# Per-buffer completion semaphores for the embedding gathers, with the transpose waits recounted

A Trainium2 kernel in raw Bass, reviewed for correctness before it was run.

## The reference

~~~python
import numpy as np
import jax
import jax.numpy as jnp
def _softmax(x, axis=-1):
    return jax.nn.softmax(x, axis=axis)
def _gelu(x):
    return jax.nn.gelu(x, approximate=True)
def _silu(x):
    return jax.nn.silu(x)
def _sigmoid(x):
    return jax.nn.sigmoid(x)
def _layernorm(x, axis=-1, eps=1e-05):
    m = jnp.mean(x, axis=axis, keepdims=True)
    v = jnp.var(x, axis=axis, keepdims=True)
    return (x - m) / jnp.sqrt(v + eps)
def _scatter_add(tgt, idx, src, axis=0):
    return tgt.at[idx].add(src)
def _segment_sum(src, seg, n):
    return jax.ops.segment_sum(src, seg, n)
kernel_name = 'mk_dlrm_tower_d1_rec_r8_d8b130'
def setup_inputs(seed: int=0):
    np.random.seed(seed)
    _w = jnp.asarray
    def _rec_inputs():
        import jax
        import jax.numpy as jnp
        _tk = jax.random.key(seed)
        dense_ctx = jax.random.normal(jax.random.fold_in(_tk, 190), (1024, 16), jnp.float32)
        ids = jnp.stack([jax.random.randint(jax.random.fold_in(_tk, 200 + f), (1024,), 0, v, jnp.int32) for f, v in enumerate([125000, 1250, 1000, 1000, 1000, 125000, 12500, 1250, 1250, 1000, 125000, 12500, 125000, 1000, 12500, 1000, 1250, 1000, 125000, 1250, 1000, 1000, 1250, 1250])], axis=1)
        tbl_0 = 0.05 * jax.random.normal(jax.random.fold_in(_tk, 500 + 0), (125000, 16), jnp.float32)
        tbl_1 = 0.05 * jax.random.normal(jax.random.fold_in(_tk, 500 + 1), (1250, 16), jnp.float32)
        tbl_2 = 0.05 * jax.random.normal(jax.random.fold_in(_tk, 500 + 2), (1000, 16), jnp.float32)
        tbl_3 = 0.05 * jax.random.normal(jax.random.fold_in(_tk, 500 + 3), (1000, 16), jnp.float32)
        tbl_4 = 0.05 * jax.random.normal(jax.random.fold_in(_tk, 500 + 4), (1000, 16), jnp.float32)
        tbl_5 = 0.05 * jax.random.normal(jax.random.fold_in(_tk, 500 + 5), (125000, 16), jnp.float32)
        tbl_6 = 0.05 * jax.random.normal(jax.random.fold_in(_tk, 500 + 6), (12500, 16), jnp.float32)
        tbl_7 = 0.05 * jax.random.normal(jax.random.fold_in(_tk, 500 + 7), (1250, 16), jnp.float32)
        tbl_8 = 0.05 * jax.random.normal(jax.random.fold_in(_tk, 500 + 8), (1250, 16), jnp.float32)
        tbl_9 = 0.05 * jax.random.normal(jax.random.fold_in(_tk, 500 + 9), (1000, 16), jnp.float32)
        tbl_10 = 0.05 * jax.random.normal(jax.random.fold_in(_tk, 500 + 10), (125000, 16), jnp.float32)
        tbl_11 = 0.05 * jax.random.normal(jax.random.fold_in(_tk, 500 + 11), (12500, 16), jnp.float32)
        tbl_12 = 0.05 * jax.random.normal(jax.random.fold_in(_tk, 500 + 12), (125000, 16), jnp.float32)
        tbl_13 = 0.05 * jax.random.normal(jax.random.fold_in(_tk, 500 + 13), (1000, 16), jnp.float32)
        tbl_14 = 0.05 * jax.random.normal(jax.random.fold_in(_tk, 500 + 14), (12500, 16), jnp.float32)
        tbl_15 = 0.05 * jax.random.normal(jax.random.fold_in(_tk, 500 + 15), (1000, 16), jnp.float32)
        tbl_16 = 0.05 * jax.random.normal(jax.random.fold_in(_tk, 500 + 16), (1250, 16), jnp.float32)
        tbl_17 = 0.05 * jax.random.normal(jax.random.fold_in(_tk, 500 + 17), (1000, 16), jnp.float32)
        tbl_18 = 0.05 * jax.random.normal(jax.random.fold_in(_tk, 500 + 18), (125000, 16), jnp.float32)
        tbl_19 = 0.05 * jax.random.normal(jax.random.fold_in(_tk, 500 + 19), (1250, 16), jnp.float32)
        tbl_20 = 0.05 * jax.random.normal(jax.random.fold_in(_tk, 500 + 20), (1000, 16), jnp.float32)
        tbl_21 = 0.05 * jax.random.normal(jax.random.fold_in(_tk, 500 + 21), (1000, 16), jnp.float32)
        tbl_22 = 0.05 * jax.random.normal(jax.random.fold_in(_tk, 500 + 22), (1250, 16), jnp.float32)
        tbl_23 = 0.05 * jax.random.normal(jax.random.fold_in(_tk, 500 + 23), (1250, 16), jnp.float32)
        _rk = jax.random.fold_in(_tk, 7)
        W_top1 = 0.0693375 * jax.random.normal(jax.random.fold_in(_tk, 801), (208, 512), jnp.float32)
        W_top2 = 0.0441942 * jax.random.normal(jax.random.fold_in(_tk, 802), (512, 256), jnp.float32)
        W_top3 = 0.0625 * jax.random.normal(jax.random.fold_in(_tk, 803), (256, 1), jnp.float32)
        b_top1 = jnp.zeros((512,), jnp.float32)
        b_top2 = jnp.zeros((256,), jnp.float32)
        return (dense_ctx, ids, tbl_0, tbl_1, tbl_2, tbl_3, tbl_4, tbl_5, tbl_6, tbl_7, tbl_8, tbl_9, tbl_10, tbl_11, tbl_12, tbl_13, tbl_14, tbl_15, tbl_16, tbl_17, tbl_18, tbl_19, tbl_20, tbl_21, tbl_22, tbl_23, W_top1, b_top1, W_top2, b_top2, W_top3)
    dense_ctx, ids, tbl_0, tbl_1, tbl_2, tbl_3, tbl_4, tbl_5, tbl_6, tbl_7, tbl_8, tbl_9, tbl_10, tbl_11, tbl_12, tbl_13, tbl_14, tbl_15, tbl_16, tbl_17, tbl_18, tbl_19, tbl_20, tbl_21, tbl_22, tbl_23, W_top1, b_top1, W_top2, b_top2, W_top3 = _rec_inputs()
    def _L0_rec_setup():
        import jax, jax.numpy as jnp
        import numpy as np
        B, F, D = (512, 24, 16)
        LAYER_SIZES = [64, 64, 64]
        def _cin_forward(X0, Ws):
            F_ = X0.shape[1]
            Xk = X0
            outs = []
            for W in Ws:
                H_prev = Xk.shape[1]
                Wr = W.reshape(F_, H_prev, W.shape[1])
                Xk = jnp.einsum('bfd,bhd,fho->bod', X0, Xk, Wr)
                outs.append(Xk.sum(axis=2))
            return jnp.concatenate(outs, axis=1)
        key = jax.random.key(seed)
        k0, k1, k2, k3 = jax.random.split(key, 4)
        X0 = jax.random.normal(k0, (B, F, D), dtype=jnp.float32)
        prev = F
        Ws = []
        for k, h in zip((k1, k2, k3), LAYER_SIZES):
            Ws.append(jax.random.normal(k, (prev * F, h), dtype=jnp.float32) * 0.01)
            prev = h
        return {'X0': X0, 'W0': Ws[0], 'W1': Ws[1], 'W2': Ws[2]}
    _L0_rec_all = _L0_rec_setup()
    _L0_rec_in = {k: v for k, v in _L0_rec_all.items() if k in ('W0', 'W1', 'W2')}
    del _L0_rec_all
    return {'dense_ctx': dense_ctx, 'ids': ids, 'tbl_0': tbl_0, 'tbl_1': tbl_1, 'tbl_2': tbl_2, 'tbl_3': tbl_3, 'tbl_4': tbl_4, 'tbl_5': tbl_5, 'tbl_6': tbl_6, 'tbl_7': tbl_7, 'tbl_8': tbl_8, 'tbl_9': tbl_9, 'tbl_10': tbl_10, 'tbl_11': tbl_11, 'tbl_12': tbl_12, 'tbl_13': tbl_13, 'tbl_14': tbl_14, 'tbl_15': tbl_15, 'tbl_16': tbl_16, 'tbl_17': tbl_17, 'tbl_18': tbl_18, 'tbl_19': tbl_19, 'tbl_20': tbl_20, 'tbl_21': tbl_21, 'tbl_22': tbl_22, 'tbl_23': tbl_23, 'W_top1': W_top1, 'b_top1': b_top1, 'W_top2': W_top2, 'b_top2': b_top2, 'W_top3': W_top3, 'L0_rec_W0': _L0_rec_in['W0'], 'L0_rec_W1': _L0_rec_in['W1'], 'L0_rec_W2': _L0_rec_in['W2']}
def reference(dense_ctx, ids, tbl_0, tbl_1, tbl_2, tbl_3, tbl_4, tbl_5, tbl_6, tbl_7, tbl_8, tbl_9, tbl_10, tbl_11, tbl_12, tbl_13, tbl_14, tbl_15, tbl_16, tbl_17, tbl_18, tbl_19, tbl_20, tbl_21, tbl_22, tbl_23, W_top1, b_top1, W_top2, b_top2, W_top3, L0_rec_W0, L0_rec_W1, L0_rec_W2):
    import jax
    import jax.numpy as jnp
    def _L0_rec_ref(X0, W0, W1, W2):
        import jax, jax.numpy as jnp
        import numpy as np
        B, F, D = (512, 24, 16)
        LAYER_SIZES = [64, 64, 64]
        def _cin_forward(X0, Ws):
            F_ = X0.shape[1]
            Xk = X0
            outs = []
            for W in Ws:
                H_prev = Xk.shape[1]
                Wr = W.reshape(F_, H_prev, W.shape[1])
                Xk = jnp.einsum('bfd,bhd,fho->bod', X0, Xk, Wr)
                outs.append(Xk.sum(axis=2))
            return jnp.concatenate(outs, axis=1)
        return _cin_forward(X0, (W0, W1, W2))
    e = jnp.stack([tbl_0[ids[:, 0]], tbl_1[ids[:, 1]], tbl_2[ids[:, 2]], tbl_3[ids[:, 3]], tbl_4[ids[:, 4]], tbl_5[ids[:, 5]], tbl_6[ids[:, 6]], tbl_7[ids[:, 7]], tbl_8[ids[:, 8]], tbl_9[ids[:, 9]], tbl_10[ids[:, 10]], tbl_11[ids[:, 11]], tbl_12[ids[:, 12]], tbl_13[ids[:, 13]], tbl_14[ids[:, 14]], tbl_15[ids[:, 15]], tbl_16[ids[:, 16]], tbl_17[ids[:, 17]], tbl_18[ids[:, 18]], tbl_19[ids[:, 19]], tbl_20[ids[:, 20]], tbl_21[ids[:, 21]], tbl_22[ids[:, 22]], tbl_23[ids[:, 23]]], axis=1)
    z = _L0_rec_ref(e, L0_rec_W0, L0_rec_W1, L0_rec_W2)
    z = z.reshape(z.shape[0], -1)
    h = jnp.concatenate([z, dense_ctx], axis=1)
    h = jnp.maximum(h @ W_top1 + b_top1, 0.0)
    h = jnp.maximum(h @ W_top2 + b_top2, 0.0)
    y = h @ W_top3
    return y
_drawn_inputs = setup_inputs
def setup_inputs(seed=0):
    import zlib
    import numpy as np
    out = dict(_drawn_inputs(seed))
    spreads = {'b_top1': (0.0, 0.1), 'b_top2': (0.0, 0.1)}
    factors = {'tbl_0': 8.0,
     'tbl_1': 8.0,
     'tbl_2': 8.0,
     'tbl_3': 8.0,
     'tbl_4': 8.0,
     'tbl_5': 8.0,
     'tbl_6': 8.0,
     'tbl_7': 8.0,
     'tbl_8': 8.0,
     'tbl_9': 8.0,
     'tbl_10': 8.0,
     'tbl_11': 8.0,
     'tbl_12': 8.0,
     'tbl_13': 8.0,
     'tbl_14': 8.0,
     'tbl_15': 8.0,
     'tbl_16': 8.0,
     'tbl_17': 8.0,
     'tbl_18': 8.0,
     'tbl_19': 8.0,
     'tbl_20': 8.0,
     'tbl_21': 8.0,
     'tbl_22': 8.0,
     'tbl_23': 8.0,
     'L0_rec_W0': 8.0,
     'L0_rec_W1': 8.0,
     'L0_rec_W2': 8.0}
    for name, (base, spread) in spreads.items():
        noise = np.random.default_rng([zlib.crc32(name.encode()), seed]).standard_normal(out[name].shape)
        drawn = base * np.exp(spread * noise) if base else spread * noise
        out[name] = jnp.asarray(drawn.astype(out[name].dtype))
    for name, factor in factors.items():
        out[name] = (out[name] * factor).astype(out[name].dtype)
    return out
~~~

## The kernel before

This version failed with a semaphore race:

~~~text
SemaphoreRace: PE (I-1953) waits for semaphore $106 gathered0 >= 128, which can be met by Pool (I-56) (incremented it to 16), Pool (I-59) (incremented it to 32), Pool (I-62) (incremented it to 48), Pool (I-65) (incremented it to 64), Pool (I-68) (incremented it to 80), Pool (I-71) (incremented it to 96), Pool (I-74) (incremented it to 112), Pool (I-77) (incremented it to 128) and also by Pool (I-80) (incremented it to 144), Pool (I-83) (incremented it to 160), Pool (I-86) (incremented it to 176), Pool (I-89) (incremented it to 192), Pool (I-92) (incremented it to 208), Pool (I-95) (incremented it to 224), Pool (I-98) (incremented it to 240), Pool (I-101) (incremented it to 256): on hardware the wait may pass after either.
~~~

~~~python
from contextlib import ExitStack
import concourse.bass as bass
from concourse import mybir
F32 = mybir.dt.float32
ALU = mybir.AluOpType
ACT = mybir.ActivationFunctionType
AX = mybir.AxisListType
BATCH, F, D, H, DENSE = 1024, 24, 16, 64, 16
M1, M2 = 512, 256
TILE_ROWS = 128
TILES = BATCH // TILE_ROWS
UNITS = 2 * TILES
W = 4
GROUPS = UNITS // W
ROWS_U = TILE_ROWS // 2
COLS = ROWS_U * D
HALF = COLS // 2
RB = 8
KB = HALF // 128
FR, HR = 8, 16
NI, NJ = F // FR, H // HR
NP2 = NI * NJ
J3 = F // 2 + 1
ROWS_Q = KB * RB
GQ = W * ROWS_Q
GROWS = 2 * GQ
QUARTERS = 4
SHIFT = ROWS_U // QUARTERS
PAD = SHIFT * (QUARTERS - 1)
SETS = 2
ZR = 5
AS = 3
WARM = (20, 40, 10, 8, 40)
X0_STORES = 16 * 3
PER_SLOT = NI + NP2
def diag_block(k):
    return QUARTERS * (k % 2) + k // 2
def made_x1(u, i):
    return i + 1 if u == 0 else NI + PER_SLOT * (u - 1) + i + 1
def made_x2(u, n):
    return NI + PER_SLOT * u + (NI if u + 1 < UNITS else 0) + n + 1
def uses(u):
    return u // 2 + 1
def cin_tower(nc, dense_t, ids, tables, small_ids, small_tables, small_rows, chunks, w0a, w0b, w1, w2, wt1, bt1, wt2, bt2, wt3, ident, mask, out):
    x0_dram = nc.dram_tensor("x0_scratch", [TILES, 2, F + FR, COLS], F32, kind="Internal").ap()
    CR = small_tables.shape[0]
    HOT = [(k, c) for k in range(SETS) for c in range(chunks[k])]
    ctx = ExitStack()
    with ctx:
        def sb(name, shape, dt=F32):
            return ctx.enter_context(nc.sbuf_tensor(name, shape, dt))
        def bank(name):
            return ctx.enter_context(nc.psum_tensor(name, [128, 512], F32))
        def sem(name):
            return ctx.enter_context(nc.semaphore(name))
        ids_sb = sb("ids_sb", [128, TILES * F], mybir.dt.int32)
        id_sb = sb("id_sb", [128, 128])
        mask_sb = sb("mask_sb", [128, RB])
        w0_sb = sb("w0_sb", [128, NI, H])
        w0m_sb = sb("w0m_sb", [128, NI, H])
        w0s_sb = sb("w0s_sb", [128, NI, H])
        w1_sb = sb("w1_sb", [128, NI, NJ, H])
        w2_sb = sb("w2_sb", [128, F // 2, H])
        wt1a_sb = sb("wt1a_sb", [H + DENSE, M1])
        wt1b_sb = sb("wt1b_sb", [2 * H, M1])
        wt2_sb = sb("wt2_sb", [128, M1 // 128, M2])
        wt3_sb = sb("wt3_sb", [128, M2 // 128])
        bt1_sb = sb("bt1_sb", [128, M1 // 128])
        bt2_sb = sb("bt2_sb", [128, M2 // 128])
        small_sb = sb("small_sb", [CR, len(HOT), FR, D])
        small_rows_sb = sb("small_rows_sb", [CR, max(chunks)])
        small_ids_sb = [sb(f"small_ids_sb{k}", [CR, FR * TILE_ROWS], mybir.dt.int32) for k in range(SETS)]
        x0_small = [[sb(f"x0_small{k}{g}", [D, FR // 4, TILE_ROWS]) for g in range(4)] for k in range(SETS)]
        x0_rows = [sb(f"x0_rows{p}", [128, F * D]) for p in range(2)]
        x0_cols = sb("x0_cols", [128, NI, TILE_ROWS])
        x0_shift = [sb(f"x0_shift{e}", [128, PAD + COLS]) for e in range(2)]
        x0_blocks = sb("x0_blocks", [128, 2, 128])
        A = [[sb(f"A{a}{i}", [128, COLS]) for i in range(NI)] for a in range(AS)]
        B = [[sb(f"B{e}{j}", [128, COLS]) for j in range(NJ)] for e in range(2)]
        C = [sb(f"C{i}", [128, COLS]) for i in range(NI)]
        Z = [sb(f"Z{r}", [128, COLS]) for r in range(ZR)]
        x1_sb = [sb(f"x1_sb{e}", [128, HALF]) for e in range(2)]
        x2_sb = sb("x2_sb", [128, HALF])
        x2_rows = sb("x2_rows", [128, KB, 128])
        x0_diag = [sb(f"x0_diag{e}", [128, 2 * KB, 2 * J3, RB]) for e in range(2)]
        G = sb("G", [128, J3, GROWS])
        z1_q = sb("z1_q", [128, BATCH // 2])
        dense_y = sb("dense_y", [2 * DENSE + 1, BATCH])
        dense_sb, y_sb = dense_y[0:DENSE, :], dense_y[2 * DENSE:2 * DENSE + 1, :]
        z1_dense = sb("z1_dense", [H + DENSE, GROWS])
        z23 = sb("z23", [128, GROWS])
        h1 = [sb(f"h1_{m}", [128, GROWS]) for m in range(M1 // 128)]
        h2 = [sb(f"h2_{m}", [128, GROWS]) for m in range(M2 // 128)]
        ps_x2 = [bank(f"ps_x2{e}") for e in range(2)]
        ps_x1 = bank("ps_x1")
        ps_x2r = bank("ps_x2r")
        ps_g = [bank(f"ps_g{q}") for q in range(2)]
        ps_x0 = bank("ps_x0")
        ps_x0r = ps_x0
        ps_tower = bank("ps_tower")
        ps_small = [ps_g, ps_x2]
        ids_in = sem("ids_in")
        small_rows_in = sem("small_rows_in")
        small_in = [sem(f"small_in{k}") for k in range(SETS)]
        small_ids_in = [sem(f"small_ids_in{k}") for k in range(SETS)]
        gathered = [sem(f"gathered{i}") for i in range(NI)]
        ident_in, mask_in, w0_in, w1_in, tower_in = (sem(n) for n in (
            "ident_in", "mask_in", "w0_in", "w1_in", "tower_in"))
        A_in = [[sem(f"A_in{a}{i}") for i in range(NI)] for a in range(AS)]
        B_in = [[sem(f"B_in{e}{j}") for j in range(NJ)] for e in range(2)]
        C_in = [sem(f"C_in{i}") for i in range(NI)]
        x0_shift_in = [sem(f"x0_shift_in{e}") for e in range(2)]
        x0_stored, y_stored = sem("x0_stored"), sem("y_stored")
        part_stored = [sem(f"part_stored{i}") for i in range(NI)]
        small_stored = sem("small_stored")
        x0_turned, hot_used, z_used, x2_turned, x0r_turned, g_summed = (sem(n) for n in (
            "x0_turned", "hot_used", "z_used", "x2_turned", "x0r_turned", "g_summed"))
        z3_summed, h1_summed, h2_summed, y_summed = (sem(n) for n in (
            "z3_summed", "h1_summed", "h2_summed", "y_summed"))
        x0_copied, x1_copied, x2_copied, x2r_copied = (sem(n) for n in (
            "x0_copied", "x1_copied", "x2_copied", "x2r_copied"))
        small_copied = sem("small_copied")
        blocks_ready, diag_ready, g_copied = sem("blocks_ready"), sem("diag_ready"), sem("g_copied")
        z12_ready, z3_ready, h1_ready, h2_ready, y_ready = (sem(n) for n in (
            "z12_ready", "z3_ready", "h1_ready", "h2_ready", "y_ready"))
        z_ready, z1_ready, w0_ready = sem("z_ready"), sem("z1_ready"), sem("w0_ready")
        hot_ready, diag_fixed = sem("hot_ready"), sem("diag_fixed")
        def after(engine, semaphore, count):
            if count > 0:
                engine.wait_ge(semaphore, count)
        def store_small(engine, k, e, stored):
            for g in range(4):
                engine.wait_ge(small_copied, 2 * (4 * k + g + 1))
                v = x0_dram[0:1, e, FR * (k + 1) + g:FR * (k + 2):4, :].rearrange("t f (d b) -> (t d) f b", d=D)
                engine.dma_start(v, x0_small[k][g][:, :, ROWS_U * e:ROWS_U * (e + 1)]).then_inc(stored, 16)
        block = ctx.enter_context(nc.Block())
        @block.gpsimd
        def _(pool):
            pool.dma_start(ids_sb[:, :], ids).then_inc(ids_in, 16)
            pool.wait_ge(ids_in, 16)
            def gather(t, f):
                pool.indirect_dma_start(
                    out=x0_rows[t % 2][:, f * D:(f + 1) * D], out_offset=None, in_=tables[f],
                    in_offset=bass.IndirectOffsetOnAxis(ap=ids_sb[:, t * F + f:t * F + f + 1], axis=0),
                ).then_inc(gathered[f // FR], 16)
            for f in range(FR):
                gather(0, f)
            for t in range(1, TILES):
                after(pool, x0_turned, t - 1)
                for f in range(F):
                    gather(t, f)
        @block.sync
        def _(sp):
            sp.dma_start(id_sb[:, :], ident).then_inc(ident_in, 16)
            sp.dma_start(small_rows_sb[:, :], small_rows).then_inc(small_rows_in, 16)
            for k in range(SETS):
                src = small_ids[k:k + 1, :].to_broadcast([CR, FR * TILE_ROWS])
                sp.dma_start(small_ids_sb[k][:, :], src).then_inc(small_ids_in[k], 16)
                at = slice(sum(chunks[:k]), sum(chunks[:k + 1]))
                sp.dma_start(small_sb[:, at, :, :], small_tables[:, at, :, :]).then_inc(small_in[k], 16)
            sp.dma_start(w0_sb[:, :, :], w0a).then_inc(w0_in, 16)
            sp.dma_start(w0m_sb[:, :, :], w0b).then_inc(w0_in, 16)
            sp.dma_start(mask_sb[:, :], mask).then_inc(mask_in, 16)
            sp.dma_start(w1_sb[:, :, :, :], w1).then_inc(w1_in, 16)
            def load_a(u, i):
                src = x0_dram[u // 2:u // 2 + 1, u % 2, FR * i:FR * (i + 1), :]
                sp.dma_start(A[u % AS][i][:, :], src.to_broadcast([HR, FR, COLS])).then_inc(A_in[u % AS][i], 16)
            def load_c(u, i):
                src = x0_dram[u // 2:u // 2 + 1, u % 2, FR * i:FR * i + HR, :].rearrange("t f c -> (t f) c")
                sp.dma_start(C[i][:, :], src.unsqueeze(1).to_broadcast([HR, FR, COLS])).then_inc(C_in[i], 16)
            def load_b(u, j):
                for q in range(2):
                    src = x1_sb[u % 2][H * q + j:H * (q + 1):NJ, :].unsqueeze(1)
                    sp.dma_start(B[u % 2][j][:, HALF * q:HALF * (q + 1)], src.to_broadcast([HR, FR, HALF]))\
                        .then_inc(B_in[u % 2][j], 16)
            def load_shift(u):
                src = x0_dram[u // 2:u // 2 + 1, u % 2, :, :].rearrange("t f c -> (t f) c")
                for h in range(QUARTERS):
                    at = PAD - SHIFT * h
                    sp.dma_start(x0_shift[u % 2][h:128:QUARTERS, at:at + COLS], src).then_inc(x0_shift_in[u % 2], 16)
            store_small(sp, 0, 1, small_stored)
            sp.wait_ge(part_stored[1], 16 * 4)
            load_a(0, 1)
            sp.wait_ge(part_stored[0], 32)
            load_a(0, 0)
            load_c(0, 0)
            sp.wait_ge(part_stored[2], 16 * 4)
            load_c(0, 1)
            load_a(0, 2)
            load_c(0, 2)
            store_small(sp, 1, 1, small_stored)
            load_a(1, 0)
            sp.wait_ge(small_stored, 16 * 4 * SETS)
            load_a(1, 1)
            load_a(1, 2)
            sp.wait_ge(x1_copied, 1)
            load_b(0, 0)
            for i in range(NI):
                sp.wait_ge(z_ready, made_x1(0, i))
                load_c(1, i)
            for j in range(1, NJ):
                load_b(0, j)
            load_shift(0)
            load_shift(1)
            for dst, src in ((w2_sb[:, :, :], w2), (wt1a_sb[:, :], wt1[0]), (wt1b_sb[:, :], wt1[1]),
                             (wt2_sb[:, :, :], wt2), (wt3_sb[:, :], wt3), (bt1_sb[:, :], bt1),
                             (bt2_sb[:, :], bt2), (dense_sb[:, :], dense_t)):
                sp.dma_start(dst, src).then_inc(tower_in, 16)
            def next_a(u):
                sp.wait_ge(x0_stored, X0_STORES * (u // 2))
                for i in range(NI):
                    if u >= AS:
                        sp.wait_ge(z_ready, made_x2(u - AS, NP2 - NI + i))
                    load_a(u, i)
            def next_b(u):
                sp.wait_ge(x1_copied, u + 1)
                for j in range(NJ):
                    if u >= 2:
                        sp.wait_ge(z_ready, made_x2(u - 2, NI * j + NI - 1))
                    load_b(u, j)
            def next_c(u):
                for i in range(NI):
                    sp.wait_ge(z_ready, made_x1(u - 1, i))
                    load_c(u, i)
            def next_shift(u):
                sp.wait_ge(blocks_ready, u - 1)
                load_shift(u)
            for u in range(UNITS):
                if 0 < u < UNITS - 2:
                    next_a(u + 2)
                if u + 1 < UNITS:
                    next_b(u + 1)
                if u == 0:
                    next_a(2)
                if u + 2 < UNITS:
                    next_c(u + 2)
                    next_shift(u + 2)
            sp.wait_ge(y_ready, GROUPS)
            sp.dma_start(out, y_sb[:, :]).then_inc(y_stored, 16)
            sp.wait_ge(y_stored, 16)
        @block.vector
        def _(dve):
            dve.wait_ge(small_rows_in, 16)
            for n, (k, c) in enumerate(HOT):
                if c == 0:
                    dve.wait_ge(small_ids_in[k], 16)
                if n >= ZR:
                    dve.wait_ge(hot_used, n - ZR + 1)
                nc.vector.tensor_scalar(Z[n % ZR][0:CR, :], small_ids_sb[k][:, :], small_rows_sb[:, c:c + 1],
                                        None, ALU.is_equal).then_inc(hot_ready, 1)
            dve.wait_ge(mask_in, 16)
            for e in range(2):
                for k in range(2 * KB):
                    nc.vector.tensor_copy(x0_diag[e][:, k, F, :], mask_sb[:, :])
                last = nc.vector.memset(x0_diag[e][:, :, F + 1, :], 0.0)
            last.then_inc(diag_fixed, 1)
            dve.wait_ge(w0_in, 32)
            nc.vector.tensor_tensor(w0s_sb[:, :, :], w0_sb[:, :, :], w0m_sb[:, :, :], ALU.add)\
                .then_inc(w0_ready, 1)
            def by_d(x):
                return x[:, :].rearrange("p (d q b) -> p q d b", d=D, q=2)
            def by_q(x):
                return x[:, :].rearrange("p (q d b) -> p q d b", d=D, q=2)
            def cross1(u, i):
                s = made_x1(u, i) - 1
                dve.wait_ge(A_in[u % AS][i], 16 * (u // AS + 1))
                dve.wait_ge(C_in[i], 16 * (u + 1))
                after(dve, z_used, s - ZR + 1)
                nc.vector.tensor_tensor(by_q(Z[s % ZR]), by_d(A[u % AS][i]), by_d(C[i]), ALU.mult)\
                    .then_inc(z_ready, 1)
            def cross2(u, n):
                s, j, i = made_x2(u, n) - 1, n // NI, n % NI
                if i == 0:
                    dve.wait_ge(B_in[u % 2][j], 32 * uses(u))
                after(dve, z_used, s - ZR + 1)
                nc.vector.tensor_tensor(by_q(Z[s % ZR]), by_d(A[u % AS][i]), by_q(B[u % 2][j]), ALU.mult)\
                    .then_inc(z_ready, 1)
            def sum_x1(u):
                dve.wait_ge(x1_copied, u + 1)
                nc.vector.tensor_reduce(
                    z1_q[:, u * ROWS_Q:(u + 1) * ROWS_Q],
                    x1_sb[u % 2][:, :].rearrange("p (d b) -> p b d", d=D), AX.X, ALU.add)\
                    .then_inc(z1_ready, 1)
            dve.wait_ge(hot_used, len(HOT))
            for i in range(NI):
                cross1(0, i)
            sum_x1(0)
            for u in range(UNITS):
                if u + 1 < UNITS:
                    for i in range(NI):
                        cross1(u + 1, i)
                for n in range(NP2):
                    cross2(u, n)
                    if n == 4 and u + 1 < UNITS:
                        sum_x1(u + 1)
        def mm(out, lhsT, rhs, start=True, stop=True):
            return nc.tensor.matmul(out, lhsT, rhs, start=start, stop=stop)
        @block.tensor
        def _(pe):
            def turn_x0_part(t, i):
                pe.wait_ge(gathered[i], 16 * FR * (t + 1 if i == 0 else t))
                return nc.tensor.transpose(ps_x0[:, 128 * i:128 * (i + 1)],
                                           x0_rows[t % 2][:, 128 * i:128 * (i + 1)], id_sb[:, :])
            def turn_x0(t, spread):
                pe.wait_ge(x0_copied, t)
                after(pe, diag_ready, spread)
                for i in range(NI):
                    last = turn_x0_part(t, i)
                last.then_inc(x0_turned, 1)
            def keep_warm(n):
                for _ in range(n):
                    nc.tensor.transpose(ps_tower[:, 0:128], id_sb[:, :], id_sb[:, :])
            def cross1(u, i):
                s = made_x1(u, i) - 1
                if i == 0:
                    after(pe, x1_copied, u)
                pe.wait_ge(z_ready, s + 1)
                for q in range(2):
                    m = mm(ps_x1[H * q:H * (q + 1), :], w0s_sb[:, i, :], Z[s % ZR][:, HALF * q:HALF * (q + 1)],
                           i == 0, i == NI - 1)
                m.then_inc(z_used, 1)
            def cross2(u, n):
                s, j, i = made_x2(u, n) - 1, n // NI, n % NI
                if n == 0:
                    after(pe, x2_copied, u - 1)
                pe.wait_ge(z_ready, s + 1)
                for q in range(2):
                    m = mm(ps_x2[u % 2][H * q:H * (q + 1), :], w1_sb[:, i, j, :], Z[s % ZR][:, HALF * q:HALF * (q + 1)],
                           n == 0, n == NP2 - 1)
                m.then_inc(z_used, 1)
            def turn_x2(u):
                pe.wait_ge(x2_copied, u + 1)
                after(pe, x2r_copied, u)
                for k in range(KB):
                    last = nc.tensor.transpose(ps_x2r[:, 128 * k:128 * (k + 1)],
                                               x2_sb[:, 128 * k:128 * (k + 1)], id_sb[:, :])
                last.then_inc(x2_turned, 1)
            def turn_x0_blocks(u, tiles_turned):
                pe.wait_ge(blocks_ready, u + 1)
                pe.wait_ge(x0_copied, tiles_turned)
                after(pe, diag_ready, u)
                for k in range(2):
                    last = nc.tensor.transpose(ps_x0r[:, 128 * k:128 * (k + 1)], x0_blocks[:, k, :], id_sb[:, :])
                last.then_inc(x0r_turned, 1)
            def sum_g(u, q):
                if q == 0:
                    pe.wait_ge(x2r_copied, u + 1)
                    pe.wait_ge(diag_ready, u + 1)
                after(pe, g_copied, 2 * u - 1 + q)
                for k in range(KB):
                    for par in range(2):
                        last = mm(ps_g[q][H * par:H * (par + 1), J3 * RB * k:J3 * RB * (k + 1)],
                                  x2_rows[:, k, H * q:H * (q + 1)],
                                  x0_diag[u % 2][:, diag_block(KB * q + k), par:2 * J3:2, :])
                last.then_inc(g_summed, 1)
            def sum_z3(g, js=range(F // 2)):
                if js[0] == 0:
                    pe.wait_ge(g_copied, 2 * W * (g + 1))
                    after(pe, y_ready, g)
                for j in js:
                    for q in range(2):
                        last = mm(ps_tower[H * (1 - q):H * (2 - q), 0:GQ], w2_sb[:, j, :],
                                  G[:, j, GQ * q:GQ * (q + 1)], j == 0, j == F // 2 - 1)
                if js[-1] == F // 2 - 1:
                    last.then_inc(z3_summed, 1)
            def sum_h1(g, m, banks=(ps_tower,)):
                if m == 0:
                    pe.wait_ge(z12_ready, 4 * (g + 1))
                    pe.wait_ge(z3_ready, 2 * (g + 1))
                if m >= len(banks):
                    pe.wait_ge(h1_ready, M1 // 128 * g + m + 1 - len(banks))
                ps = banks[m % len(banks)][:, 0:GROWS]
                mm(ps, wt1a_sb[:, 128 * m:128 * (m + 1)], z1_dense[:, :], True, False)
                mm(ps, wt1b_sb[:, 128 * m:128 * (m + 1)], z23[:, :], False, True).then_inc(h1_summed, 1)
            def sum_h2(g, m, banks=(ps_tower,)):
                pe.wait_ge(h1_ready, M1 // 128 * (g + 1))
                if m >= len(banks):
                    pe.wait_ge(h2_ready, M2 // 128 * g + m + 1 - len(banks))
                for k in range(M1 // 128):
                    last = mm(banks[m % len(banks)][:, 0:GROWS], wt2_sb[:, k, 128 * m:128 * (m + 1)],
                              h1[k][:, :], k == 0, k == M1 // 128 - 1)
                last.then_inc(h2_summed, 1)
            def sum_y(g):
                pe.wait_ge(h2_ready, M2 // 128 * (g + 1))
                for k in range(M2 // 128):
                    last = mm(ps_tower[0:1, 0:GROWS], wt3_sb[:, k:k + 1], h2[k][:, :], k == 0, k == M2 // 128 - 1)
                last.then_inc(y_summed, 1)
            def tower(g, w, n):
                if w == 0 and n in (8, 9, 10):
                    at = 4 * (n - 8)
                    sum_z3(g, range(at, at + F // 6))
                if w == 1 and n in (2, 5, 8):
                    sum_h1(g, n // 3)
                if (w, n) == (2, 2):
                    sum_h1(g, 3)
                if (w, n) == (2, 8):
                    sum_h2(g, 0)
                if (w, n) == (3, 2):
                    sum_h2(g, 1)
                if (w, n) == (3, 7):
                    sum_y(g)
            def slot(u):
                g, w = u // W, u % W
                if u == W:
                    pe.wait_ge(tower_in, 16 * 8)
                if u + 1 < UNITS:
                    for i in range(NI):
                        cross1(u + 1, i)
                if u > 0:
                    turn_x2(u - 1)
                for n in range(NP2):
                    cross2(u, n)
                    if n == 2:
                        turn_x0_blocks(u, 1 if u == 0 else min(u // 2 + 2, TILES))
                    if u > 0 and n in (3, 4):
                        sum_g(u - 1, n - 3)
                    if g > 0:
                        tower(g - 1, w, n)
                    if u == 0 and n == 6:
                        turn_x0(1, 1)
                    if u % 2 == 1 and u // 2 + 2 < TILES and n == 6:
                        turn_x0(u // 2 + 2, u + 1)
            pe.wait_ge(ident_in, 16)
            keep_warm(WARM[0])
            for n, (k, c) in enumerate(HOT):
                if c == 0:
                    pe.wait_ge(small_in[k], 16)
                pe.wait_ge(hot_ready, n + 1)
                for f in range(FR):
                    g, half = f % 4, f // 4
                    last = mm(ps_small[k][half][32 * g:32 * g + D, 0:TILE_ROWS], small_sb[:, n, f, :],
                              Z[n % ZR][0:CR, TILE_ROWS * f:TILE_ROWS * (f + 1)], c == 0, c == chunks[k] - 1)
                last.then_inc(hot_used, 1)
                if (k, c) == (1, 2):
                    turn_x0_part(0, 0).then_inc(x0_turned, 1)
            pe.wait_ge(w0_ready, 1)
            keep_warm(WARM[1])
            for i in range(NI):
                cross1(0, i)
                keep_warm(WARM[2 + i])
            pe.wait_ge(w1_in, 16)
            pe.wait_ge(diag_fixed, 1)
            for u in range(UNITS):
                slot(u)
            turn_x2(UNITS - 1)
            for q in range(2):
                sum_g(UNITS - 1, q)
            sum_z3(GROUPS - 1)
            for m in range(M1 // 128):
                sum_h1(GROUPS - 1, m, (ps_tower, ps_x0))
            for m in range(M2 // 128):
                sum_h2(GROUPS - 1, m, (ps_tower, ps_x0))
            sum_y(GROUPS - 1)
        @block.scalar
        def _(act):
            def copy_x0(t):
                act.wait_ge(x0_turned, t + 1)
                after(act, x0_stored, X0_STORES * (t - 1))
                if t == 1:
                    act.wait_ge(part_stored[0], 32)
                nc.scalar.copy(x0_cols[:, :, :].rearrange("p i b -> p (i b)"), ps_x0[:, 0:NI * TILE_ROWS])\
                    .then_inc(x0_copied, 1)
            def store_x0_part(t, i, stored):
                v = x0_dram[t:t + 1, :, FR * i:FR * (i + 1), :].rearrange("t e f (d b) -> (t f d) e b", d=D)
                src = x0_cols[:, i % NI, :].rearrange("p (e b) -> p e b", e=2)
                act.dma_start(v, src).then_inc(stored, 16)
            def store_x0(t):
                act.wait_ge(x0_copied, t + 1)
                for e in range(2):
                    v = x0_dram[t:t + 1, e, 0:F, :].rearrange("t (i f) (d b) -> (t f d) i b", d=D, i=NI)
                    act.dma_start(v, x0_cols[:, :, ROWS_U * e:ROWS_U * (e + 1)]).then_inc(x0_stored, 16)
                store_x0_part(t, NI, x0_stored)
            def order_x0(u):
                act.wait_ge(x0_shift_in[u % 2], 16 * QUARTERS * uses(u))
                after(act, x0r_turned, u)
                nc.scalar.copy(x0_blocks[:, :, :].rearrange("p k (d b) -> p k d b", d=D),
                               x0_shift[u % 2][:, PAD:PAD + COLS].rearrange("p (d c) -> p d c", d=D)[:, :, 0:SHIFT]
                               .rearrange("p d (k b) -> p k d b", k=2))\
                    .then_inc(blocks_ready, 1)
            def copy_x1(u):
                act.wait_ge(z_used, made_x1(u, NI - 1))
                if u >= 2:
                    for j in range(NJ):
                        act.wait_ge(B_in[u % 2][j], 32 * uses(u - 2))
                    act.wait_ge(z1_ready, u - 1)
                nc.scalar.copy(x1_sb[u % 2][:, :], ps_x1[:, :]).then_inc(x1_copied, 1)
            def copy_x2(u):
                act.wait_ge(z_used, made_x2(u, NP2 - 1))
                after(act, x2_turned, u)
                nc.scalar.copy(x2_sb[:, :].rearrange("p (k d b) -> p k d b", d=D, b=RB),
                               ps_x2[u % 2][:, :].rearrange("p (d k b) -> p k d b", d=D, b=RB)).then_inc(x2_copied, 1)
            def copy_x2_rows(u):
                act.wait_ge(x2_turned, u + 1)
                after(act, g_summed, 2 * u)
                nc.scalar.copy(x2_rows[:, :, :].rearrange("p k n -> p (k n)"), ps_x2r[:, :])\
                    .then_inc(x2r_copied, 1)
            def spread_x0(u):
                act.wait_ge(x0r_turned, u + 1)
                after(act, g_summed, 2 * (u - 1))
                for b in range(RB):
                    last = nc.scalar.activation(
                        x0_diag[u % 2][:, :, 0:F, b].rearrange("p (k h) f -> p k h f", k=2),
                        ps_x0r[:, 0:256].rearrange("p (k f h) -> p k h f", k=2, h=QUARTERS)[:, :, :, 0:F],
                        ACT.Copy, scale=mask_sb[:, b:b + 1])
                last.then_inc(diag_ready, 1)
            def copy_g(u, q):
                g, w = u // W, u % W
                act.wait_ge(g_summed, 2 * u + q + 1)
                if w == 0 and q == 0:
                    after(act, z3_summed, g)
                    after(act, z12_ready, 4 * g)
                at = GQ * q + ROWS_Q * w
                nc.scalar.copy(
                    G[:, :, at:at + ROWS_Q].rearrange("p j (k b) -> p k j b", b=RB),
                    ps_g[q][:, 0:KB * J3 * RB].rearrange("p (k j b) -> p k j b", k=KB, j=J3))\
                    .then_inc(g_copied, 1)
            def copy_z12(g):
                act.wait_ge(z1_ready, W * (g + 1))
                act.wait_ge(g_copied, 2 * W * (g + 1))
                after(act, h1_summed, M1 // 128 * g)
                for q in range(2):
                    nc.scalar.copy(z1_dense[0:H, GQ * q:GQ * (q + 1)],
                                   z1_q[H * q:H * (q + 1), GQ * g:GQ * (g + 1)]).then_inc(z12_ready, 1)
                nc.scalar.copy(z1_dense[H:H + DENSE, :], dense_sb[:, GROWS * g:GROWS * (g + 1)])\
                    .then_inc(z12_ready, 1)
                nc.scalar.copy(z23[0:H, :], G[0:H, J3 - 1, :]).then_inc(z12_ready, 1)
            def copy_z3(g):
                act.wait_ge(z3_summed, g + 1)
                for q in range(2):
                    nc.scalar.copy(z23[H:2 * H, GQ * q:GQ * (q + 1)], ps_tower[H * (1 - q):H * (2 - q), 0:GQ])\
                        .then_inc(z3_ready, 1)
            def relu_h1(g, m, banks=(ps_tower,)):
                act.wait_ge(h1_summed, M1 // 128 * g + m + 1)
                if m == 0:
                    after(act, h2_summed, M2 // 128 * g)
                nc.scalar.activation(h1[m][:, :], banks[m % len(banks)][:, 0:GROWS], ACT.Relu, bias=bt1_sb[:, m:m + 1])\
                    .then_inc(h1_ready, 1)
            def relu_h2(g, m, banks=(ps_tower,)):
                act.wait_ge(h2_summed, M2 // 128 * g + m + 1)
                if m == 0:
                    after(act, y_summed, g)
                nc.scalar.activation(h2[m][:, :], banks[m % len(banks)][:, 0:GROWS], ACT.Relu, bias=bt2_sb[:, m:m + 1])\
                    .then_inc(h2_ready, 1)
            def copy_y(g):
                act.wait_ge(y_summed, g + 1)
                nc.scalar.copy(y_sb[:, GROWS * g:GROWS * (g + 1)], ps_tower[0:1, 0:GROWS]).then_inc(y_ready, 1)
            def slot(u):
                g, w = u // W, u % W
                if u == W:
                    act.wait_ge(tower_in, 16 * 8)
                towers = g > 0
                if u > 0:
                    copy_x2(u - 1)
                order_x0(u)
                if u + 1 < UNITS:
                    copy_x1(u + 1)
                if u > 0:
                    copy_x2_rows(u - 1)
                if towers and w == 1:
                    relu_h1(g - 1, 0)
                if towers and w == 2:
                    relu_h1(g - 1, 3)
                if towers and w == 3:
                    relu_h2(g - 1, 1)
                spread_x0(u)
                if u > 0:
                    for q in range(2):
                        copy_g(u - 1, q)
                if towers and w == 0:
                    copy_z12(g - 1)
                if towers and w == 1:
                    relu_h1(g - 1, 1)
                if u == 0:
                    copy_x0(1)
                    store_x0(1)
                if u % 2 == 1 and u // 2 + 2 < TILES:
                    copy_x0(u // 2 + 2)
                    store_x0(u // 2 + 2)
                if towers and w == 0:
                    copy_z3(g - 1)
                if towers and w == 1:
                    relu_h1(g - 1, 2)
                if towers and w == 2:
                    relu_h2(g - 1, 0)
                if towers and w == 3:
                    copy_y(g - 1)
            def copy_small(k):
                act.wait_ge(hot_used, sum(chunks[:k + 1]))
                for g in range(4):
                    for half in range(2):
                        nc.scalar.copy(x0_small[k][g][:, half, :],
                                       ps_small[k][half][32 * g:32 * g + D, 0:TILE_ROWS]).then_inc(small_copied, 1)
                store_small(act, k, 0, part_stored[k + 1])
            copy_small(0)
            act.wait_ge(x0_turned, 1)
            nc.scalar.copy(x0_cols[:, 0, :], ps_x0[:, 0:TILE_ROWS]).then_inc(x0_copied, 1)
            act.wait_ge(x0_copied, 1)
            store_x0_part(0, 0, part_stored[0])
            store_x0_part(0, NI, part_stored[0])
            copy_small(1)
            copy_x1(0)
            act.wait_ge(mask_in, 16)
            for u in range(UNITS):
                slot(u)
            copy_x2(UNITS - 1)
            copy_x2_rows(UNITS - 1)
            for q in range(2):
                copy_g(UNITS - 1, q)
            copy_z12(GROUPS - 1)
            copy_z3(GROUPS - 1)
            for m in range(M1 // 128):
                relu_h1(GROUPS - 1, m, (ps_tower, ps_x0))
            for m in range(M2 // 128):
                relu_h2(GROUPS - 1, m, (ps_tower, ps_x0))
            copy_y(GROUPS - 1)
def kernel(**inputs):
    import numpy as np
    import concourse.bacc as bacc
    from concourse import mybir as mb
    from concourse.bass_utils import run_bass_kernel_spmd
    a = {k: np.asarray(v) for k, v in inputs.items()}
    rows = [a[f"tbl_{f}"].shape[0] for f in range(F)]
    by_size = sorted(range(F), key=lambda f: rows[f])
    sets = [by_size[:FR], by_size[FR:SETS * FR]]
    order = by_size[SETS * FR:] + sets[0] + sets[1]
    most = [max(rows[f] for f in fs) for fs in sets]
    cr = 128
    chunks = [-(-m // cr) for m in most]
    small_tables = np.zeros((FR, sum(chunks) * cr, D), np.float32)
    for k, fs in enumerate(sets):
        at = cr * sum(chunks[:k])
        for n, f in enumerate(fs):
            small_tables[n, at:at + rows[f]] = a[f"tbl_{f}"]
    ids = a["ids"][:, order]
    w0 = a["L0_rec_W0"].reshape(F, F, H)[order][:, order]
    w0a = np.zeros((HR, FR, NI, H), w0.dtype)
    w0b = np.zeros((HR, FR, NI, H), w0.dtype)
    for i in range(NI):
        for g in range(HR):
            w0a[g, :, i] = w0[FR * i:FR * (i + 1), (FR * i + g) % F]
            if g >= FR:
                w0b[g, :, i] = w0[(FR * i + g) % F, FR * i:FR * (i + 1)]
    w1 = a["L0_rec_W1"].reshape(F, H, H)[order].reshape(NI, FR, HR, NJ, H).transpose(2, 1, 0, 3, 4)
    w2 = a["L0_rec_W2"].reshape(F, H, H)[order].reshape(F // 2, 128, H).transpose(1, 0, 2)
    wt1 = a["W_top1"]
    arrays = {
        "dense_t": a["dense_ctx"].reshape(GROUPS, W, 2, ROWS_Q, DENSE).transpose(4, 0, 2, 1, 3).reshape(DENSE, BATCH),
        "ids": ids.reshape(TILES, 128, F).transpose(1, 0, 2).reshape(128, TILES * F),
        "small_ids": ids[0:TILE_ROWS, FR:].transpose(1, 0).reshape(SETS, FR * TILE_ROWS),
        "small_tables": small_tables.reshape(FR, sum(chunks), cr, D).transpose(2, 1, 0, 3),
        "small_rows": np.arange(max(chunks) * cr, dtype=np.float32).reshape(max(chunks), cr).transpose(1, 0),
        "w0a": w0a.reshape(128, NI, H),
        "w0b": w0b.reshape(128, NI, H),
        "w1": w1.reshape(128, NI, NJ, H),
        "w2": w2,
        "wt1_z1_dense": np.concatenate([wt1[0:H], wt1[3 * H:]], axis=0),
        "wt1_z2_z3": wt1[H:3 * H],
        "bt1": a["b_top1"].reshape(M1 // 128, 128).transpose(1, 0),
        "wt2": a["W_top2"].reshape(M1 // 128, 128, M2).transpose(1, 0, 2),
        "bt2": a["b_top2"].reshape(M2 // 128, 128).transpose(1, 0),
        "wt3": a["W_top3"].reshape(M2 // 128, 128).transpose(1, 0),
        "ident": np.eye(128, dtype=np.float32),
        "mask": np.tile(np.eye(RB, dtype=np.float32), (128 // RB, 1)),
    }
    for f in range(F):
        arrays[f"tbl_{f}"] = a[f"tbl_{f}"]
    nc = bacc.Bacc("TRN2", target_bir_lowering=False, num_devices=1)
    arrays = {k: np.ascontiguousarray(v) for k, v in arrays.items()}
    ap = {k: nc.dram_tensor(k, v.shape, mb.dt.from_np(v.dtype), kind="ExternalInput").ap()
          for k, v in arrays.items()}
    out = nc.dram_tensor("y", (1, BATCH), F32, kind="ExternalOutput").ap()
    cin_tower(nc, ap["dense_t"], ap["ids"], [ap[f"tbl_{f}"] for f in order],
              ap["small_ids"], ap["small_tables"], ap["small_rows"], chunks, ap["w0a"], ap["w0b"],
              ap["w1"], ap["w2"], (ap["wt1_z1_dense"], ap["wt1_z2_z3"]), ap["bt1"], ap["wt2"], ap["bt2"],
              ap["wt3"], ap["ident"], ap["mask"], out)
    y = run_bass_kernel_spmd(nc, [arrays], core_ids=[0]).results[0]["y"]
    return y.reshape(GROUPS, 2, W, ROWS_Q).transpose(0, 2, 1, 3).reshape(BATCH, 1)
~~~

## The change

The embedding gathers alternate between two row buffers, so their completion counts are now kept per buffer and per 128-column part, in place of one count per part shared by both buffers. The transposes on the tensor engine wait on the count of the buffer they read, with a target derived from how often that buffer and part have been filled. Tile 0 gathers only the large-table part, so parts 1 and 2 of the even buffer have one filling fewer. The aim is that the gathers of one tile can run alongside the previous tile's without being mistaken for them.

~~~diff
--- before.py
+++ after.py
@@ -102,9 +102,9 @@
         ids_in = sem("ids_in")
         small_rows_in = sem("small_rows_in")
         small_in = [sem(f"small_in{k}") for k in range(SETS)]
         small_ids_in = [sem(f"small_ids_in{k}") for k in range(SETS)]
-        gathered = [sem(f"gathered{i}") for i in range(NI)]
+        gathered = [[sem(f"gathered{p}{i}") for i in range(NI)] for p in range(2)]
         ident_in, mask_in, w0_in, w1_in, tower_in = (sem(n) for n in (
             "ident_in", "mask_in", "w0_in", "w1_in", "tower_in"))
         A_in = [[sem(f"A_in{a}{i}") for i in range(NI)] for a in range(AS)]
         B_in = [[sem(f"B_in{e}{j}") for j in range(NJ)] for e in range(2)]
@@ -141,9 +141,9 @@
             def gather(t, f):
                 pool.indirect_dma_start(
                     out=x0_rows[t % 2][:, f * D:(f + 1) * D], out_offset=None, in_=tables[f],
                     in_offset=bass.IndirectOffsetOnAxis(ap=ids_sb[:, t * F + f:t * F + f + 1], axis=0),
-                ).then_inc(gathered[f // FR], 16)
+                ).then_inc(gathered[t % 2][f // FR], 16)
             for f in range(FR):
                 gather(0, f)
             for t in range(1, TILES):
                 after(pool, x0_turned, t - 1)
@@ -297,9 +297,10 @@
             return nc.tensor.matmul(out, lhsT, rhs, start=start, stop=stop)
         @block.tensor
         def _(pe):
             def turn_x0_part(t, i):
-                pe.wait_ge(gathered[i], 16 * FR * (t + 1 if i == 0 else t))
+                times = t // 2 + (0 if i > 0 and t % 2 == 0 else 1)
+                pe.wait_ge(gathered[t % 2][i], 16 * FR * times)
                 return nc.tensor.transpose(ps_x0[:, 128 * i:128 * (i + 1)],
                                            x0_rows[t % 2][:, 128 * i:128 * (i + 1)], id_sb[:, :])
             def turn_x0(t, spread):
                 pe.wait_ge(x0_copied, t)
~~~

## The check

The check is the build for the chip, then a run in the instruction-level simulator with its race detector on. The run must end, and the outputs must be finite and agree with the reference within bounds. The ways it can end:

A. it passes
B. a data race: two accesses to the same memory (SBUF, PSUM or DRAM) that nothing orders, a PSUM bank conflict among them
C. a semaphore race: a wait that different increments can meet, or an increment or clear that is not ordered with a wait and can change what the wait sees
D. deadlock or hang: instructions wait on each other for ever, whether the build finds the cycle, the simulator stops, or the run times out
E. NaN or inf turns up in an output or on the way
F. wrong values: finite, but they differ from the reference by more than the check allows
G. a read of memory that was never written or still holds another tile's data, or an access out of bounds
H. the build refuses the kernel: no space, an operand or instruction that the hardware rules do not allow, or a check of the builder such as low-precision accumulation
I. the chip stops the program with an error

## The review, before the run

**Gather counts.** `gather(t, f)` raises `gathered[t % 2][f // FR]` by 16, so one filling of a part is 8 × 16 = 128. Tile 0 fills part 0 only. The new target uses `times = t // 2 + (0 if i > 0 and t % 2 == 0 else 1)`.
- Even buffer, part 0, t = 0, 2, 4, 6: 1, 2, 3, 4 fillings, or 128 to 512.
- Even buffer, parts 1 and 2, t = 2, 4, 6: 1, 2, 3 fillings. This matches, since tile 0 adds nothing there.
- Odd buffer, all parts, t = 1, 3, 5, 7: 1, 2, 3, 4 fillings.

Every wait asks for the full sum issued so far on its semaphore, so completion order inside a tile does not matter.

**Can a later tile meet an earlier wait?** Tile 1 starts with no wait, but it now counts on the odd semaphores. Tile t ≥ 2 issues after `after(pool, x0_turned, t - 1)`. `x0_turned` reaches t-1 on the last transpose of tile t-2, behind all of that tile's `gathered` waits in PE order. So t=2 cannot raise `gathered[0][0]` before the wait for 128, and t=3 waits for `x0_turned` 2, behind tile 1's three waits. The same edge protects `x0_rows[t % 2]` from being overwritten before it is read.

**Other DMA semaphores, which the earlier stop may have hidden.**
- `A_in`: reloading for u waits on `made_x2(u - AS, NP2 - NI + i)`, behind DVE's wait for the old load.
- `B_in`: two DMAs make 32 per use. Reloading waits on `made_x2(u - 2, NI * j + NI - 1)` and `x1_copied`. ACT's wait in `copy_x1` precedes that `x1_copied`.
- `C_in`: reloading waits on `made_x1(u - 1, i)`.
- `x0_shift_in`: 64 per use, reloaded after `blocks_ready` u-1.
- `part_stored` (32, 64, 64), `small_stored` (128), `tower_in` (128), `w0_in` (32): each wait is for the total.
- `x0_stored`: 48 per tile. SP may wait for 48k while tile k+1 stores run, but ACT itself waits for 48k in `copy_x0` before issuing those, so the first 48k are always the right ones. This deserves the least trust, since it depends on the detector following that ACT edge.

**PSUM.**
- `ps_x0` alternates between tile and block transposes, guarded by `x0_copied` and `diag_ready`. Slot 1 needs `x0_copied` 2, slots 2 and 3 need 3, and slot 12 needs 8; all are produced earlier.
- `ps_x2` first holds the one-hot results. `cross2(0, 0)` needs `z_ready` 7, hence B, hence `x1_copied` 1, which ACT raises after `copy_small(1)`.
- `ps_g` is likewise behind `x2r_copied`.
- `ps_tower` passes z3, h1, h2 and y through `z3_ready`, `h1_ready`, `h2_ready` and `y_ready`.
- The one-hot groups each own a bank and quadrant (2 banks × 4 quadrants for 8 fields), so no start flag clears a neighbour.

**Deadlock.** Chunks are 8 and 10, so `(k, c) == (1, 2)` exists and tile 0's turn is issued. DVE and PE visit products in the same order; `made_x1`/`made_x2` count 1 to 240 without gaps. In slot 0 the chain B(0,·), `turn_x0_blocks`, `spread_x0(0)`, `turn_x0(1, 1)`, `store_x0(1)`, `next_a(2)` has no cycle. Later slots repeat with one slot of slack.

**Uninitialised reads.** Columns 128 to 383 of `x0_rows[0]` are first read at t=2, after tile 2 fills them. `x0_shift` reads columns 48 to 1023, inside all four shifted loads. The two fixed `x0_diag` columns are ordered by `diag_fixed`.

**Layout and numerics.** The wrapped pair folding in `w0a`/`w0b`, `w1` (h = 4·hr + j), and `w2` (parity on partition halves) match the on-chip layouts. Everything is fp32, and row ids stay far below 2^24.

**Resources.** About 73 semaphores of the 256 on the core, of which some are reserved; SBUF use is unchanged.

Chances: A 0.85, B 0.04, C 0.05, D 0.02, E 0.005, F 0.02, G 0.01, H 0.004, I 0.001.

Forecast: A.

## The result

The version passed the check. It also gave the right result on a Trainium2 chip.

## Why

**What the earlier run decides.** The version before stopped at the wait `gathered0 >= 128`. On `gathered[0]` only tile 0 asks for 128: `16 * FR * (t + 1 if i == 0 else t)` with t = 0 and i = 0 gives 16 × 8 × 1. Its rightful increments are the first eight gathers, which run the count from 16 to 128.

The tool names eight more, running from 144 to 256. These are tile 1's part-0 gathers. `after(pool, x0_turned, t - 1)` at t = 1 asks for 0, so Pool issues them with no wait, while tile 0's gathers may still be in flight. The DMA page of the Trainium skill says why that matters: two DMAs in flight on one semaphore can fill each other's count before the first has landed.

**What the change does.** `gathered[t % 2][f // FR]` puts tile 1 on the odd semaphores, so nothing in tile 1 can raise the count that tile 0's transpose waits for. The gather code, the Pool waits and the buffers stay the same. Only the semaphores and the targets differ, and the race report is gone.

**Why two sets are enough.** From t = 2 on, tile t may issue once `x0_turned` is t - 1, which is given by the last transpose of tile t - 2. The next tile on the same parity therefore starts behind every `gathered` wait of the previous one. For tile 2 this is `turn_x0_part(0, 0).then_inc(x0_turned, 1)`, which follows the wait for 128. The same edge keeps `x0_rows[t % 2]` from being overwritten before it has been read. A Pool wait looser by one tile would have let tile 2 raise `gathered[0][0]` and write `x0_rows[0]` under tile 0 (not run).

Eight gathers of one tile still share a semaphore. That is safe because the wait asks for the whole sum of what may have been issued on it.

**The targets.** One filling is 8 × 16 = 128. The number of fillings when tile t is turned is:
- odd buffer, every part, t = 1, 3, 5, 7: 1, 2, 3, 4, which is `t // 2 + 1`;
- even buffer, part 0, t = 0, 2, 4, 6: 1, 2, 3, 4, again `t // 2 + 1`;
- even buffer, parts 1 and 2, t = 2, 4, 6: 1, 2, 3, which is `t // 2`, because tile 0 gathers only `range(FR)`.

Without the exception for i > 0, the transpose of tile 2's part 1 would wait for 256 while tile 2 brings the count to 128. In Pool's order the next gathers on that semaphore belong to tile 4, and they stand behind `x0_turned` 3, which is tile 2's own last transpose. PE would wait for Pool and Pool for PE (not run). With the old formula left in place, tile 1's part 0 would ask for 256 of 128, and tile 3's gathers stand behind tile 1's last transpose in the same way (not run).

**The rest.** `x0_stored` may look like a second shared count. `copy_x0(t)` waits for `X0_STORES * (t - 1)` before tile t's stores are issued, so SP's waits for 48 per tile have one meaning. `A_in`, `B_in`, `C_in` and `x0_shift_in` are kept per buffer and reloaded behind a consumer's count.

**Not settled.** The earlier run ended at its first report, so whether later tiles' waits would also have been reported is not shown, though the old code gives them the same pattern. The margin to the error bound and the running time are not shown either.

## On a chip

A simulator pass leaves open the order in which DMA engines really finish; the DMA page of the Trainium skill says they finish independently and that only the full count means the data has landed. This version also gave the right result on a Trainium2 chip, which agrees with the ordering but does not prove it for every timing; the proof is the counting in the code.

## The review in hindsight

The review was right. The deciding step was its section "Can a later tile meet an earlier wait?": it saw that tile 1 starts with no wait but now counts on the odd semaphores, and that tile t ≥ 2 stands behind the transposes of tile t-2. Together with its table of fillings, including the missing even-buffer filling for parts 1 and 2, this closes both the race and the hang that a wrong target would cause.

It also went on to the other DMA counts "which the earlier stop may have hidden", which is needed when a version has only been run up to its first error. Its least trusted place, `x0_stored`, held for the reason it gave.

Not every PSUM reuse was written out: for one, the last group's `sum_h1` and `sum_h2` also use `ps_x0`. That one is safe, since `sum_g(UNITS - 1, 0)` first waits for `diag_ready` 16, after the last `spread_x0` has read that bank.

## What to carry to other kernels

When DMAs of two buffers can be in flight together and a wait asks for less than their whole sum, give each buffer its own completion semaphore, and check that the next filling of the same buffer is issued only behind the wait on the previous one and behind the reads of what that one brought. After splitting a shared count, recount every target from the fillings that really happen, with the first trip by hand, since a shortened first trip shifts some targets and not others. When the earlier version stopped at its first race, check the other shared counts as well.
